# A change to a kernel

A Trainium2 kernel in raw Bass. Each change is traced through the code before it is run; then its result is given, and at the end why.

## The inputs

From the reference program:

~~~python
kernel_name = 'mk_adaln_attn_ffn_d1_seqx_r8_47e517'
~~~

The reference program's inputs, by name, type and shape:

~~~text
x: float32 [4, 256, 256]
fside_BxSxS_0: float32 [4, 256, 256]
cond_512: float32 [4, 64]
L0_cond_w: float32 [256]
L0_cond_u: float32 [256]
L0_attn_W_K: float32 [16, 128, 256]
L0_attn_W_Q: float32 [16, 128, 256]
L0_attn_W_V: float32 [16, 128, 256]
L0_attn_W_O: float32 [256, 2048]
L0_cond2_w: float32 [256]
L0_cond2_u: float32 [256]
L0_ffn_gate_w: float32 [8, 256]
L0_ffn_expert_w: float32 [8, 256, 256]
L0_ffn_expert_b: float32 [8, 256]
~~~

## The kernel

This version passes the check below. Parts that the changes do not touch are left out, as marked.

~~~python
import concourse.bass as bass
import concourse.mybir as mybir
from concourse.alu_op_type import AluOpType as ALU
ACT = mybir.ActivationFunctionType
AX = mybir.AxisListType
F32, F32R, U32 = mybir.dt.float32, mybir.dt.float32r, mybir.dt.uint32
P = 128
B, T, C = 4, 256, 256
TD = 64
H, DH = 16, 128
E = 8
CB = C // P
N = B * T
GROUPS, GH = 4, 4
TT = T // P
SLOT_Q, SLOT_K, SLOT_V, SLOT_O = range(4)
EXPERT_SLOTS = (SLOT_V, SLOT_Q, SLOT_K, SLOT_O)
SCALE = float(DH) ** -0.5
MASKED = -1e10
HUGE = 3.0e38
LIMIT = 30.0
EXP_LIMIT = 10686474581524.463
BLOCKS = [(g, b) for b in range(B) for g in (0, 1)] + [(g, b) for g in (2, 3) for b in range(B)]
UNITS = GH * len(BLOCKS)
LAST_BLOCK = [max(i for i, (g, _) in enumerate(BLOCKS) if g == group) for group in range(GROUPS)]
CONDS = [(b, w) for w in (0, 1) for b in range(B)]
COND_START = (None, None, 5, 13, 21, 29, 37, 45)
COND_DVE, COND_ACT, COND_POOL = (13, 13), (9, 7), (5, 5)
DVE_PLACES = {"min": (-3, "E"), "xd": (0, "M"), "xn": (1, "M"), "gd": (2, "M"), "gn": (3, "M"), "den": (4, "M"),
              "r0": (5, "M"), "r1": (6, "M"), "y": (7, "M")}
ACT_PLACES = {"exps": (-2, "E"), "sxd": (0, "E"), "sxn": (1, "E"), "e1": (2, "E"), "yhi": (7, "E")}
POOL_PLACES = {"ekv": 0, "clamp": 2, "den": 3, "eukv": 4, "num": 5, "y_low": 8}
DVE_FIRST = {"xd": (0, "M"), "xn": (0, "E"), "gd": (1, "M"), "gn": (1, "E"), "den": (2, "M"), "r0": (2, "E"), "r1": (3, "M"), "y": (4, "M")}
ACT_FIRST = {"sxd": (0, "E"), "sxn": (1, "M"), "e1": (1, "E"), "yhi": (4, "E")}
POOL_FIRST = {"ekv": 0, "clamp": 1, "den": 2, "eukv": 3, "num": 4, "y_low": 5}
REFILL = {1: (("qk", 0, 0), ("qk", 1, 1), ("v", 0, 1), ("qk", 2, 2), ("v", 1, 2), ("qk", 3, 3), ("o", 0, 5), ("o", 1, 8)),
          2: (("qk", 0, 25), ("qk", 1, 26), ("v", 0, 26), ("qk", 2, 27), ("v", 1, 27), ("qk", 3, 29), ("o", 0, 32), ("o", 1, 33)),
          3: (("qk", 0, 34), ("qk", 1, 35), ("qk", 2, 37), ("qk", 3, 40), ("v", 0, 41), ("v", 1, 42), ("o", 0, 43), ("o", 1, 45)),
          4: (("v", 0, 48), ("v", 1, 49), ("qk", 0, 50), ("qk", 1, 51), ("qk", 2, 52), ("qk", 3, 53), ("o", 0, 54), ("o", 1, 55))}
SHARES_ACT = (2, 3)
GATE_STEPS = 14
WARM = 5
def cond_base(n, per_kind):
    return sum(per_kind[CONDS[m][1]] for m in range(2 - n % 2, n, 2))
def build(nc, ctx, ap):
    def sb(name, shape, dt):
        return ctx.enter_context(nc.sbuf_tensor(name, shape, dt))
    def sem(name):
        return ctx.enter_context(nc.semaphore(name))
    xT = sb("xT", [P, B, CB, T], F32)
# ... lines 51 to 54 left out
    gate_w = sb("gate_w", [P, CB, E], F32)
    expert_b = sb("expert_b", [E, C], F32)
    identf = sb("identf", [P, P], F32)
    negmask = sb("negmask", [P, 2, P], F32)
    iota = sb("iota", [P, E], F32)
    tf = sb("tf", [P, B], F32)
    tdec = sb("tdec", [P, B], F32)
    tout = sb("tout", [P, B], F32)
    thalf = sb("thalf", [P, B], F32)
    ew = sb("ew", [P, 2, CB], F32)
    decay = sb("decay", [P, 2, CB, B], F32)
    rest = sb("rest", [P, 2, CB, B], F32)
    tiles = sb("tiles", [P, 2, 7, CB, T], F32)
    num2 = sb("num2", [P, B, CB, T], F32)
    y2 = sb("y2", [P, B, CB, T], F32)
    y_hi = sb("y_hi", [P, B, CB, T], F32R)
    y_lo = sb("y_lo", [P, B, CB, T], F32R)
    raw = sb("raw", [P, 4, CB, GH * DH], F32)
    w_hi = sb("w_hi", [P, 2, 4, CB, GH * DH], F32R)
    w_lo = sb("w_lo", [P, 2, 4, CB, GH * DH], F32R)
    qk = sb("qk", [P, 2, 2, 2 * T], F32R)
# ... lines 76 to 86 left out
    logit = sb("logit", [P, TT, E], F32)
# ... lines 88 to 96 left out
    gates = sb("gates", [P, B, TT, E], F32)
    acc = fT
    def ps(name):
        return ctx.enter_context(nc.psum_tensor(name, [P, 512], F32))
    psQK = [ps("psQK0"), ps("psQK1")]
    psV = ps("psV")
    psS = [ps("psS0"), ps("psS1")]
    psT = ps("psT")
    psZ = ps("psZ")
    psO = ps("psO")
    psE = [psQK[1], psS[0], psS[1], psQK[0]]
    psB = [psQK[0], psT, psZ, psO]
    psG = psV
    psL = [psV, psQK[0], psV, psV]
    ts = psO[:, 0:B]
    in_temb, in_wu, in_late = sem("in_temb"), sem("in_wu"), sem("in_late")
    in_f0, in_f1, in_f23, in_x0, in_x1, in_x23 = (sem(f"in_{n}") for n in ("f0", "f1", "f23", "x0", "x1", "x23"))
    raw_v, raw_qk, raw_o = sem("raw_v"), sem("raw_qk"), sem("raw_o")
    consts, const_step, ones_set, tsummed = sem("consts"), sem("const_step"), sem("ones_set"), sem("tsummed")
    pre_dve, pre_act = sem("pre_dve"), sem("pre_act")
# ... lines 117 to 120 left out
    wlo_v, wlo_qk, wlo_o = sem("wlo_v"), sem("wlo_qk"), sem("wlo_o")
    qk_done, qk_hi_done, qk_ready = sem("qk_done"), sem("qk_hi_done"), sem("qk_ready")
    v_done, v_hi_done, v_ready = sem("v_done"), sem("v_hi_done"), sem("v_ready")
    scored, masked, maxed, exped, recipd, shared = (sem(n) for n in ("scored", "masked", "maxed", "exped", "recipd", "shared"))
    turned, pT_hi_done, pT_ready = sem("turned"), sem("pT_hi_done"), sem("pT_ready")
    pv_done, z_hi_done, z_ready = sem("pv_done"), sem("z_hi_done"), sem("z_ready")
    o_done, x_added = sem("o_done"), sem("x_added")
    tanh_done, y2_done, y2hi_done, y2lo_done = (sem(n) for n in ("tanh_done", "y2_done", "y2hi_done", "y2lo_done"))
    logits_done, gate_step, gate_soft, gates_done = (sem(n) for n in ("logits_done", "gate_step", "gate_soft", "gates_done"))
    gT_done, gT_copied, based, base_added = (sem(n) for n in ("gT_done", "gT_copied", "based", "base_added"))
    expert_done, expert_half, expert_read, stored = (sem(n) for n in ("expert_done", "expert_half", "expert_read", "stored"))
    block = ctx.enter_context(nc.Block())
    EK, EUK, EKV, XD, XN, GD, GN = range(7)
    gatesT = tiles[0:E, 0, XD:XN + 1].rearrange("e i c n -> e (i c) n")
    def cols(t, b):
        return t[:, b]
    def halves(bank):
# ... lines 138 to 146 left out
    PARTS = {"qk": GH, "v": 2, "o": 2}
# ... lines 148 to 152 left out
    def _(sp):
        def load_qk(g):
            if g:
                sp.wait_ge(wlo_qk, g * GH)
            sp.dma_start(raw[:, SLOT_Q:SLOT_K + 1], ap["weights"][g, :, SLOT_Q:SLOT_K + 1]).then_inc(raw_qk, 16)
        def load_v(g):
            if g:
                sp.wait_ge(wlo_v, g * 2)
            sp.dma_start(raw[:, SLOT_V], ap["weights"][g, :, SLOT_V]).then_inc(raw_v, 16)
        def load_o(g):
            if g:
                sp.wait_ge(wlo_o, g * 2)
            sp.dma_start(raw[:, SLOT_O], ap["weights"][g, :, SLOT_O]).then_inc(raw_o, 16)
        def load_f(lo, hi, landed):
            sp.dma_start(fT[:, lo:hi], ap["fT"][:, lo:hi]).then_inc(landed, 16)
        def load_x(lo, hi, landed):
            sp.dma_start(xT[:, lo:hi], ap["xT"][:, lo:hi]).then_inc(landed, 16)
# ... lines 170 to 174 left out
        load_f(1, 2, in_f1)
        load_o(0)
        load_x(1, 2, in_x1)
        load_f(2, 4, in_f23)
        load_x(2, 4, in_x23)
        sp.dma_start(gate_w[:], ap["gate_w"]).then_inc(in_late, 16)
        sp.dma_start(expert_b[:], ap["expert_b"]).then_inc(in_late, 16)
        for g in range(1, GROUPS + 1):
            load_v(g)
            load_qk(g)
            load_o(g)
# ... lines 186 to 203 left out
        def refill(kind, g, part):
            hi, lo = {"v": (whi_v, wlo_v), "qk": (whi_qk, wlo_qk), "o": (whi_o, wlo_o)}[kind]
            pool.wait_ge(hi, g * PARTS[kind] + part + 1)
            pool.tensor_tensor(w_view(w_lo[:, g % 2], kind, part), w_view(raw, kind, part),
                               w_view(w_hi[:, g % 2], kind, part).bitcast(F32), ALU.subtract).then_inc(lo, 1)
# ... lines 209 to 243 left out
        def at(u, f, *args):
            work.setdefault(u, []).append((f, args))
# ... lines 246 to 268 left out
    def _(act):
        def refill(kind, g, part):
            landed, hi = {"v": (raw_v, whi_v), "qk": (raw_qk, whi_qk), "o": (raw_o, whi_o)}[kind]
            act.wait_ge(landed, g * 16 + 16)
            if g > 1:
                freed, per_block = {"v": (v_done, TT), "qk": (qk_done, GH), "o": (o_done, CB)}[kind]
                act.wait_ge(freed, per_block * (LAST_BLOCK[g - 2] + 1))
            act.activation(w_view(w_hi[:, g % 2], kind, part), w_view(raw, kind, part), ACT.Copy).then_inc(hi, 1)
        def scaled(x, w, c, b):
            return act.activation(x[:, 0:T - 1], x[:, 0:T - 1], ACT.Copy, scale=rest[:, w, c, b:b + 1])
# ... lines 279 to 287 left out
        act.activation(f_ek, t0[:, EK], ACT.Exp).then_inc(f_act, 1)
        for c in range(CB):
            act.activation(f_euk[:, c], fT[:, 0, c], ACT.Exp, bias=wu[:, 1, c:c + 1]).then_inc(f_act, 1)
        act.wait_ge(pre_dve, 9)
        for c in range(CB):
            act.wait_ge(f_dve, 2 + c)
            scaled(f_xd[c], 0, c, 0).then_inc(f_act, 1)
        for c in range(CB):
            act.wait_ge(f_dve, 5 + c)
            scaled(f_xn[c], 0, c, 0).then_inc(f_act, 1)
        act.wait_ge(in_x0, 16)
        act.activation(f_e1, cols(xT, 0), ACT.Exp, scale=-1.0).then_inc(f_act, 1)
        act.wait_ge(f_act, 8)
        act.activation(f_e1, f_e1, ACT.Copy, bias=1.0).then_inc(f_act, 1)
        for h in range(GH):
            refill("qk", 0, h)
        for part in range(2):
            refill("v", 0, part)
        def cond(n):
            b, w = CONDS[n]
            k, d0, a0, p0 = n % 2, cond_base(n, COND_DVE), cond_base(n, COND_ACT), cond_base(n, COND_POOL)
            t = tiles[:, k]
            def exps():
                act.wait_ge(c_dve[k], d0 + 1)
                act.activation(t[:, EK], t[:, EK], ACT.Exp).then_inc(c_act[k], 1)
                for c in range(CB):
                    act.activation(t[:, EUK, c], fT[:, b, c], ACT.Exp,
                                   bias=wu[:, 2 * w + 1, c:c + 1]).then_inc(c_act[k], 1)
            def sxd():
                for c in range(CB):
                    act.wait_ge(c_dve[k], d0 + 2 + c)
                    scaled(t[:, XD, c], w, c, b).then_inc(c_act[k], 1)
            def sxn():
                for c in range(CB):
                    act.wait_ge(c_dve[k], d0 + 4 + c)
                    scaled(t[:, XN, c], w, c, b).then_inc(c_act[k], 1)
            def e1():
                act.wait_ge(landed_x(b), 16)
                act.wait_ge(c_dve[k], d0 + 3)
                act.wait_ge(c_pool[k], p0 + 1)
                act.activation(t[:, EK], cols(xT, b), ACT.Exp, scale=-1.0).then_inc(c_act[k], 1)
                act.wait_ge(c_act[k], a0 + 8)
                act.activation(t[:, EK], t[:, EK], ACT.Copy, bias=1.0).then_inc(c_act[k], 1)
            def yhi():
                act.wait_ge(c_dve[k], d0 + 13)
                act.activation(cols(y_hi, b), t[:, XN], ACT.Copy).then_inc(yhi_done, 1)
            return {"exps": exps, "sxd": sxd, "sxn": sxn, "e1": e1, "yhi": yhi}
# ... lines 335 to 344 left out
        def base_copy(b):
            act.wait_ge(based, b + 1)
            if b == 0:
                act.wait_ge(c_dve[1], cond_base(7, COND_DVE) + COND_DVE[1])
            act.activation(acc[:, b], psB[b][:].rearrange("p (t n) -> p t n", t=TT),
                           ACT.Copy).then_inc(base_added, 1)
        def gate_exp(b):
            act.wait_ge(gate_step, b * GATE_STEPS + 4)
            act.activation(gexp[:], gap[:], ACT.Exp).then_inc(gate_soft, 1)
        def gates_copy(b):
            act.wait_ge(gT_done, b + 1)
            act.activation(gatesT[:, b], psG[0:E, T // 2:T // 2 + T], ACT.Copy).then_inc(gT_copied, 1)
        def qk_high(u):
            act.wait_ge(qk_done, u + 1)
            if u > 1:
                act.wait_ge(scored, u - 1)
            act.activation(qk_hi[:, u % 2], psQK[u % 2][:], ACT.Copy).then_inc(qk_hi_done, 1)
        def v_high(i, t):
            act.wait_ge(v_done, TT * i + t + 1)
            if i > 1:
                act.wait_ge(pv_done, GH * (i - 1))
            act.activation(v_hi[:, i % 2, t], psV[:], ACT.Copy).then_inc(v_hi_done, 1)
        def exps(u):
            k = u % 2
            for n, (q, lo, hi) in enumerate(((1, P, 3 * P), (0, 0, P))):
                act.wait_ge(maxed, 2 * u + n + 1)
                ins = act.activation(prob[:, k, lo:hi], prob[:, k, lo:hi], ACT.Exp, scale=-1.0,
                                     bias=ntop[:, k, q:q + 1], accum_out=ssum[:, k, q:q + 1])
            ins.then_inc(exped, 1)
# ... lines 374 to 378 left out
        def pT_high(u):
            act.wait_ge(turned, u + 1)
            if u > 1:
                act.wait_ge(pv_done, u - 1)
            act.activation(pT[:, u % 2, 0, P:4 * P], psT[:, 0:3 * P], ACT.Copy).then_inc(pT_hi_done, 1)
        def z_high(u):
            i, h = u // GH, u % GH
            act.wait_ge(pv_done, u + 1)
            if i > 1:
                act.wait_ge(o_done, CB * (i - 1))
            act.activation(z_hi[:, i % 2, h], psZ[:, 0:T], ACT.Copy).then_inc(z_hi_done, 1)
        work = {}
        def at(u, place, f, *args):
            work.setdefault((u, place), []).append((f, args))
# ... lines 393 to 399 left out
                at(u, "M" if u % GH < TT and g > 1 else "E", refill, kind, g, part)
        at(56, "E", tanh, 0)
        at(57, "E", y2_high, 0)
        at(59, "E", gate_exp, 0)
        at(60, "E", tanh, 1)
        at(61, "E", y2_high, 1)
        at(62, "E", gate_exp, 1)
        at(62, "E", gates_copy, 0)
        at(63, "E", gates_copy, 1)
        at(63, "E", base_copy, 0)
        def do(u, place):
            for f, args in work.get((u, place), ()):
                f(*args)
        for c in range(CB):
            act.wait_ge(f_dve, 18 + 4 * c)
            act.activation(y_hi[:, 0, c], f_xn[c], ACT.Copy).then_inc(f_act, 1)
        for part in range(2):
            refill("o", 0, part)
        qk_high(0)
        qk_high(1)
        v_high(0, 0)
        cond(1)["exps"]()
        for u in range(UNITS):
            i, h = u // GH, u % GH
            exps(u)
# ... lines 425 to 450 left out
    def _(dve):
# ... lines 452 to 464 left out
        def forward(out, x, w, c, b):
            return dve.tensor_tensor_scan(out, dec(w, c, b), x, 0.0, ALU.mult, ALU.add)
        def backward(out, x, w, c, b):
            return dve.tensor_tensor_scan(out[:, ::-1], dec(w, c, b), x[:, ::-1], 0.0, ALU.mult, ALU.add)
        dve.wait_ge(pre_dve, 5)
        dve.wait_ge(f_act, 1)
        for c in range(CB):
            forward(f_xd[c], f_ek[:, c], 0, c, 0).then_inc(f_dve, 1)
        dve.tensor_tensor(f_ekv, f_ek, cols(fT, 0), ALU.mult).then_inc(f_dve, 1)
        for c in range(CB):
            dve.tensor_scalar(decay[:, 1, c], tdec[:], ew[:, 1, c:c + 1], None, ALU.mult).then_inc(pre_dve, 1)
        dve.wait_ge(pre_dve, 7)
        dve.tensor_scalar(rest[:], decay[:], -1.0, 1.0, ALU.mult, ALU.add).then_inc(pre_dve, 1)
        dve.wait_ge(pre_dve, 8)
        dve.scalar_tensor_tensor(rest[:], decay[:], 1.0, rest[:], ALU.add, ALU.mult).then_inc(pre_dve, 1)
        dve.wait_ge(f_dve, 4)
        for c in range(CB):
            forward(f_xn[c], f_ekv[:, c], 0, c, 0).then_inc(f_dve, 1)
# ... lines 483 to 485 left out
        dve.wait_ge(f_act, 3)
        dve.scalar_tensor_tensor(f_eukv, f_euk, EXP_LIMIT, cols(fT, 0), ALU.min, ALU.mult).then_inc(f_dve, 1)
        for c in range(CB):
            dve.wait_ge(f_act, 6 + c)
            backward(t0[:, GN, c], f_xn[c], 0, c, 0).then_inc(f_dve, 1)
        dve.tensor_scalar(tout[:], tf[:], 0.2, 0.8, ALU.mult, ALU.add).then_inc(pre_dve, 1)
        for c in range(CB):
            dve.wait_ge(f_dve, 7 + c)
            dve.scalar_tensor_tensor(f_xd[c], f_euk[:, c], EXP_LIMIT, t0[:, GD, c], ALU.min, ALU.add).then_inc(f_dve, 1)
        dve.wait_ge(pre_dve, 10)
        dve.tensor_scalar(thalf[:], tout[:], 0.5, None, ALU.mult).then_inc(pre_dve, 1)
        dve.wait_ge(f_act, 9)
        for c in range(CB):
            dve.wait_ge(f_dve, 12 + c)
            dve.scalar_tensor_tensor(f_xd[c], f_xd[c], 1e-8, f_e1[:, c], ALU.max, ALU.mult).then_inc(f_dve, 1)
        def first_y(c):
            dve.tensor_tensor(f_xn[c], f_eukv[:, c], t0[:, GN, c], ALU.add).then_inc(f_dve, 1)
            dve.wait_ge(f_dve, 17 + 4 * c)
            dve.scalar_tensor_tensor(f_xn[c], f_xn[c], tout[:, 0:1], t0[:, GD, c], ALU.mult, ALU.mult).then_inc(f_dve, 1)
        def first_y_low(c):
            dve.wait_ge(f_act, 10 + c)
            dve.tensor_tensor(y_lo[:, 0, c], f_xn[c], y_hi[:, 0, c].bitcast(F32), ALU.subtract).then_inc(f_dve, 1)
        def cond(n):
            b, w = CONDS[n]
            k, d0, a0, p0 = n % 2, cond_base(n, COND_DVE), cond_base(n, COND_ACT), cond_base(n, COND_POOL)
            t, f = tiles[:, k], cols(fT, b)
            def clamp():
                dve.wait_ge(landed_f(b), 16)
                if n == 2:
                    dve.wait_ge(f_dve, 23)
                if n > 2:
                    dve.wait_ge(c_dve[k], d0)
                    dve.wait_ge(c_act[k], a0)
                    dve.wait_ge(c_pool[k], p0)
                    if CONDS[n - 2][1] == 0:
                        dve.wait_ge(yhi_done, CONDS[n - 2][0])
                        dve.wait_ge(ylo_done, CONDS[n - 2][0])
                dve.tensor_scalar(t[:, EK], f, LIMIT, None, ALU.min).then_inc(c_dve[k], 1)
            def xd():
                dve.wait_ge(c_act[k], a0 + 1)
                for c in range(CB):
                    forward(t[:, XD, c], t[:, EK, c], w, c, b).then_inc(c_dve[k], 1)
            def xn():
                dve.wait_ge(c_pool[k], p0 + 1)
                for c in range(CB):
                    forward(t[:, XN, c], t[:, EKV, c], w, c, b).then_inc(c_dve[k], 1)
            def gd():
                for c in range(CB):
                    dve.wait_ge(c_act[k], a0 + 4 + c)
                    backward(t[:, GD, c], t[:, XD, c], w, c, b).then_inc(c_dve[k], 1)
            def gn():
                for c in range(CB):
                    dve.wait_ge(c_act[k], a0 + 6 + c)
                    backward(t[:, GN, c], t[:, XN, c], w, c, b).then_inc(c_dve[k], 1)
            def den():
                dve.wait_ge(c_pool[k], p0 + 3)
                if w == 0:
                    dve.wait_ge(c_act[k], a0 + 9)
                    dve.scalar_tensor_tensor(t[:, XD], t[:, XD], 1e-8, t[:, EK], ALU.max, ALU.mult).then_inc(c_dve[k], 1)
                else:
                    dve.tensor_scalar(t[:, XD], t[:, XD], 1e-8, None, ALU.max).then_inc(c_dve[k], 1)
            def recip(c):
                dve.wait_ge(c_dve[k], d0 + 10)
                dve.reciprocal(t[:, GD, c], t[:, XD, c]).then_inc(c_dve[k], 1)
            def y():
                dve.wait_ge(c_pool[k], p0 + 5)
                dve.wait_ge(c_dve[k], d0 + 12)
                if w == 0:
                    dve.scalar_tensor_tensor(t[:, XN], t[:, XN], tout[:, b:b + 1], t[:, GD], ALU.mult, ALU.mult).then_inc(c_dve[k], 1)
                else:
                    dve.scalar_tensor_tensor(cols(num2, b), t[:, XN], thalf[:, b:b + 1], t[:, GD], ALU.mult, ALU.mult).then_inc(c_dve[k], 1)
            return {"min": clamp, "xd": xd, "xn": xn, "gd": gd, "gn": gn, "den": den,
                    "r0": lambda: recip(0), "r1": lambda: recip(1), "y": y}
# ... lines 559 to 577 left out
        def qk_low(u):
            dve.wait_ge(qk_hi_done, u + 1)
            dve.tensor_tensor(qk_lo[:, u % 2], psQK[u % 2][:], qk_hi[:, u % 2].bitcast(F32), ALU.subtract).then_inc(qk_ready, 1)
# ... lines 581 to 597 left out
        def gate_first(b):
            n = b * GATE_STEPS
            dve.wait_ge(logits_done, b + 1)
            if b:
                dve.wait_ge(gates_done, b)
            dve.tensor_copy(logit[:].rearrange("p t e -> p (t e)"), psL[b][:, b * TT * E:(b + 1) * TT * E]).then_inc(gate_step, 1)
            dve.wait_ge(gate_step, n + 1)
            for t in range(TT):
                dve.max(best[:, t], logit[:, t]).then_inc(gate_step, 1)
            dve.wait_ge(gate_step, n + 3)
            dve.tensor_tensor(gap[:], best[:, :, 1], best[:, :, 0], ALU.subtract).then_inc(gate_step, 1)
# ... lines 609 to 626 left out
        def add_experts(j):
# ... lines 628 to 633 left out
            else:
                dve.wait_ge(base_added, b + 1)
            for e in range(2):
                part, g = psE[j % 4][:, e * C:(e + 1) * C], gates[:, b, t, 2 * slot + e:2 * slot + e + 1]
                if e:
                    dve.wait_ge(expert_half, j + 1)
                dve.scalar_tensor_tensor(a, part, g, a, ALU.mult, ALU.add).then_inc(expert_read if e else expert_half, 1)
        work = {}
        def at(u, place, f, *args):
            work.setdefault((u, place), []).append((f, args))
        for n in range(1, len(CONDS)):
# ... lines 645 to 647 left out
        for i in range(len(BLOCKS) - 2):
            at(GH * (i + 2), "M", add_output, i)
        at(57, "M", y2_last, 0)
        at(59, "M", gate_first, 0)
        at(60, "E", gate_last, 0)
        at(61, "M", y2_last, 1)
        at(62, "M", gate_first, 1)
        at(62, "E", gate_last, 1)
        at(63, "E", add_experts, 0)
        def do(u, place):
            for f, args in work.get((u, place), ()):
                f(*args)
        dve.wait_ge(f_dve, 14)
        dve.reciprocal(t0[:, GD, 0], f_xd[0]).then_inc(f_dve, 1)
        first_y(0)
        dve.wait_ge(f_dve, 15)
        dve.reciprocal(t0[:, GD, 1], f_xd[1]).then_inc(f_dve, 1)
        first_y_low(0)
        first_y(1)
        first_y_low(1)
        cond(1)["min"]()
        dve.wait_ge(consts, 3 + E)
        qk_low(0)
        qk_low(1)
# ... lines 672 to 708 left out
    def _(pe):
        def three(out, pairs, first=True, last=True):
            n = len(pairs)
            for k, ((ah, al), (bh, bl)) in enumerate(pairs):
                pe.matmul(out, ah, bh, start=first and k == 0, stop=False)
                pe.matmul(out, ah, bl, start=False, stop=False)
                ins = pe.matmul(out, al, bh, start=False, stop=last and k == n - 1)
            return ins
        def both(hi, lo, *index):
            return hi[index], lo[index]
        ALL = slice(None)
        def y_waits(b):
            if b == 0:
                pe.wait_ge(f_dve, 23)
            else:
                pe.wait_ge(ylo_done, b)
        def project_qk_half(u, c):
            (g, b), h = BLOCKS[u // GH], u % GH
            for j, slot in enumerate((SLOT_Q, SLOT_K)):
                ins = three(psQK[u % 2][:, j * T:(j + 1) * T],
                            [(both(w_hi, w_lo, ALL, g % 2, slot, c, slice(h * DH, (h + 1) * DH)),
                              both(y_hi, y_lo, ALL, b, c))], c == j == 0, c == j == CB - 1)
            return ins
        def project_qk(u):
            (g, b), h = BLOCKS[u // GH], u % GH
            pe.wait_ge(wlo_qk, g * GH + h + 1)
            y_waits(b)
            pe.wait_ge(qk_ready, u - 1)
            for c in range(CB):
                ins = project_qk_half(u, c)
            ins.then_inc(qk_done, 1)
        def project_v(i, t):
            g, b = BLOCKS[i]
            pe.wait_ge(wlo_v, 2 * (g + 1))
            y_waits(b)
            if TT * i + t:
                pe.wait_ge(v_ready, TT * i + t)
            if i == len(BLOCKS) - 1:
                pe.wait_ge(gate_step, 1)
            three(psV[:], [(both(y_hi, y_lo, ALL, b, c, slice(t * P, (t + 1) * P)),
                            both(w_hi, w_lo, ALL, g % 2, SLOT_V, c)) for c in range(CB)]).then_inc(v_done, 1)
        def scores(u):
            k = u % 2
            pe.wait_ge(qk_ready, u + 1)
            if u > 1:
                pe.wait_ge(maxed, 2 * (u - 1))
            for q, part in enumerate((qk_hi, qk_lo)):
                pe.matmul(psS[k][:, 0:T], part[:, k, 0:P], qk[:, k, :, T:T + P], start=q == 0, stop=q == 1)
            three(psS[k][:, T:2 * T], [(both(qk_hi, qk_lo, ALL, k, slice(P, T)),
                                        both(qk_hi, qk_lo, ALL, k, slice(T, 2 * T)))]).then_inc(scored, 1)
        def turn(u):
            pe.wait_ge(shared, u + 1)
            if u:
                pe.wait_ge(pT_ready, u)
            for n, c in enumerate((2, 0, 1)):
                ins = pe.transpose(psT[:, n * P:(n + 1) * P], prob[:, u % 2, c * P:(c + 1) * P], identf[:])
            ins.then_inc(turned, 1)
        def values(u):
            i, h, k = u // GH, u % GH, u % 2
            pe.wait_ge(pT_ready, u + 1)
            pe.wait_ge(v_ready, TT * (i + 1))
            if u:
                pe.wait_ge(z_ready, u)
            three(psZ[:, 0:T],
                  [(both(v_hi, v_lo, ALL, i % 2, kb, slice(h * DH, (h + 1) * DH)),
                    (pT[:, k, 0, (1 - kb) * T:(2 - kb) * T], pT[:, k, 1, (1 - kb) * T:(2 - kb) * T]))
                   for kb in range(TT)]).then_inc(pv_done, 1)
        def output(i, c):
            g = BLOCKS[i][0]
            pe.wait_ge(wlo_o, 2 * (g + 1))
            pe.wait_ge(z_ready, GH * (i + 1))
            if i:
                pe.wait_ge(x_added, i)
            o_hi, o_lo = (t[:, g % 2, SLOT_O].rearrange("p c n -> p (c n)").rearrange("p (h n) -> p h n", h=GH) for t in (w_hi, w_lo))
            three(psO[:, c * T:(c + 1) * T], [(both(o_hi, o_lo, ALL, h, slice(c * P, (c + 1) * P)),
                                               both(z_hi, z_lo, ALL, i % 2, h)) for h in range(GH)]).then_inc(o_done, 1)
        def logits(b):
            bank = psL[b]
            if b == 0:
                pe.wait_ge(in_late, 32)
                pe.wait_ge(v_ready, TT * (len(BLOCKS) - 1))
            elif b == 1:
                pe.wait_ge(qk_ready, UNITS - 1)
            elif b == 2:
                pe.wait_ge(gT_copied, 2)
            else:
                pe.wait_ge(gate_step, 2 * GATE_STEPS + 1)
            pe.wait_ge(y2_done, b + 1)
            for t in range(TT):
                o = (b * TT + t) * E
                for c in range(CB):
                    ins = pe.matmul(bank[:, o:o + E], y2[:, b, c, t * P:(t + 1) * P], gate_w[:, c], start=c == 0, stop=c == CB - 1)
            ins.then_inc(logits_done, 1)
        def gates_turn(b):
            pe.wait_ge(gates_done, b + 1)
            if b == 0:
                pe.wait_ge(v_ready, TT * len(BLOCKS))
            elif b == 1:
                pe.wait_ge(gT_copied, 1)
            elif b == 2:
                pe.wait_ge(gate_step, 3 * GATE_STEPS + 1)
            else:
                pe.wait_ge(gT_copied, 3)
            for t in range(TT):
                ins = pe.transpose(psG[0:E, (t + 1) * P:(t + 2) * P], gates[:, b, t], identf[:])
            ins.then_inc(gT_done, 1)
        def base(b):
            out = psB[b]
            if b == 0:
                pe.wait_ge(gate_step, GATE_STEPS + 1)
            elif b == 1:
                pe.wait_ge(pT_ready, UNITS)
            elif b == 2:
                pe.wait_ge(z_ready, UNITS)
            pe.wait_ge(x_added, 13 + b)
            pe.wait_ge(gT_copied, b + 1)
            for t in range(TT):
                for c in range(CB):
                    pe.matmul(out[:, t * C + c * P:t * C + (c + 1) * P], xT[:, b, c, t * P:(t + 1) * P], identf[:],
                              start=t == 0 and c == 0, stop=False, is_transpose=True)
            for t in range(TT):
                ins = pe.matmul(out[:, t * C:(t + 1) * C], gatesT[:, b, t * P:(t + 1) * P], expert_b[:],
                                start=False, stop=t == TT - 1)
            ins.then_inc(based, 1)
        def experts(j):
            b, slot, t = j // 8, j // TT % 4, j % TT
            if j > 3:
                pe.wait_ge(expert_read, j - 3)
            elif j == 0:
                pe.wait_ge(qk_ready, UNITS)
                pe.wait_ge(wlo_v, 2 * (GROUPS + 1))
                pe.wait_ge(wlo_qk, (GROUPS + 1) * GH)
                pe.wait_ge(wlo_o, 2 * (GROUPS + 1))
            elif j == 3:
                pe.wait_ge(base_added, 1)
            else:
                pe.wait_ge(maxed, 2 * (UNITS + j - 2))
            pe.wait_ge(y2lo_done, b + 1)
            three(psE[j % 4][:], [(both(y_hi, y_lo, ALL, b, c, slice(t * P, (t + 1) * P)),
                                   both(w_hi, w_lo, ALL, GROUPS % 2, EXPERT_SLOTS[slot], c)) for c in range(CB)]).then_inc(expert_done, 1)
        pe.wait_ge(ones_set, 1)
        pe.wait_ge(in_temb, 16)
        pe.matmul(ts, ones[:], temb[:], start=True, stop=True).then_inc(tsummed, 1)
# ... lines 852 to 857 left out
        pe.wait_ge(f_dve, 20)
        project_qk_half(0, 0)
        project_qk_half(1, 0)
        y_waits(0)
        project_qk_half(0, 1).then_inc(qk_done, 1)
        project_qk_half(1, 1).then_inc(qk_done, 1)
        project_v(0, 0)
        for u in range(UNITS):
            i, h = u // GH, u % GH
            scores(u)
            if h < TT and u:
                project_v(i, h)
            if u == UNITS - 2:
                logits(1)
            if u + 2 < UNITS:
                project_qk(u + 2)
            if u > 1:
                values(u - 2)
            if u:
                turn(u - 1)
            if h >= TT and i:
                output(i - 1, h - TT)
            if u == UNITS - 6:
                logits(0)
            if u == UNITS - 2:
                experts(0)
                gates_turn(0)
            if u == UNITS - 1:
                gates_turn(1)
                base(0)
                experts(1)
        experts(2)
        values(UNITS - 2)
        turn(UNITS - 1)
        experts(3)
        values(UNITS - 1)
        experts(4)
        experts(5)
        for c in range(CB):
            output(len(BLOCKS) - 1, c)
        logits(2)
        base(1)
        late = {8: [(logits, 3)], 9: [(gates_turn, 2)], 10: [(base, 2)], 12: [(gates_turn, 3)], 13: [(base, 3)]}
        for j in range(6, 8 * B):
            experts(j)
            for f, b in late.get(j, ()):
                f(b)
    return None
def lay_out(inputs):
    import numpy as np
    def channels_first(a):
        return np.ascontiguousarray(a.reshape(B, T, CB, P).transpose(3, 0, 2, 1))
    def by_channel(a):
        return a.reshape(a.shape[0], CB, P).transpose(2, 1, 0)
    weights = np.empty((GROUPS + 1, P, 4, CB, GH * DH), np.float32)
    for slot, name in ((SLOT_Q, "L0_attn_W_Q"), (SLOT_K, "L0_attn_W_K"), (SLOT_V, "L0_attn_W_V")):
        w = inputs[name]
        for g in range(GROUPS):
            weights[g, :, slot] = by_channel(w[g * GH:(g + 1) * GH].reshape(GH * DH, C))
    wo = inputs["L0_attn_W_O"].reshape(C, GROUPS, GH, DH).transpose(1, 3, 2, 0)
    weights[:GROUPS, :, SLOT_O] = wo.reshape(GROUPS, P, CB, GH * DH)
    we = inputs["L0_ffn_expert_w"].reshape(4, 2, CB, P, C).transpose(0, 3, 2, 1, 4)
    for k, slot in enumerate(EXPERT_SLOTS):
        weights[GROUPS, :, slot] = we[k].reshape(P, CB, GH * DH)
    wu = np.stack([inputs[n].reshape(CB, P).T for n in ("L0_cond_w", "L0_cond_u", "L0_cond2_w", "L0_cond2_u")], 1)
    return {
        "xT": channels_first(inputs["x"]),
        "fT": channels_first(inputs["fside_BxSxS_0"]),
        "temb": np.ascontiguousarray(inputs["cond_512"].T),
        "wu": np.ascontiguousarray(wu),
        "weights": weights,
        "gate_w": np.ascontiguousarray(by_channel(inputs["L0_ffn_gate_w"])),
        "expert_b": np.ascontiguousarray(inputs["L0_ffn_expert_b"]),
    }
def kernel(**inputs):
# ... lines 933 to 938 left out
    aps = {n: nc.dram_tensor("in_" + n, a.shape, F32, kind="ExternalInput").ap() for n, a in arrays.items()}
    aps["out"] = nc.dram_tensor("out", (N, C), F32, kind="ExternalOutput").ap()
# ... lines 941 to 945 left out
~~~

## The check

Each version is built for the chip and then run in the instruction-level simulator with its race detector on. The run must end, and the outputs must be finite and agree with the reference within bounds. A version can fail by a data race, a semaphore race, a deadlock, NaN or inf, wrong values, a read of memory that it has not written, or a refusal by the build. The simulator fills memory that was never written with NaN and refuses most reads of bytes that still belong to an earlier tile.

## Change 1, to the kernel above

~~~diff
--- before.py
+++ after.py
@@ -29,16 +29,18 @@
 DVE_PLACES = {"min": (-3, "E"), "xd": (0, "M"), "xn": (1, "M"), "gd": (2, "M"), "gn": (3, "M"), "den": (4, "M"),
               "r0": (5, "M"), "r1": (6, "M"), "y": (7, "M")}
 ACT_PLACES = {"exps": (-2, "E"), "sxd": (0, "E"), "sxn": (1, "E"), "e1": (2, "E"), "yhi": (7, "E")}
-POOL_PLACES = {"ekv": 0, "clamp": 2, "den": 3, "eukv": 4, "num": 5, "y_low": 8}
+POOL_PLACES = {"ekv": -1, "clamp": 2, "den": 3, "eukv": 4, "num": 5, "y_low": 8}
 DVE_FIRST = {"xd": (0, "M"), "xn": (0, "E"), "gd": (1, "M"), "gn": (1, "E"), "den": (2, "M"), "r0": (2, "E"), "r1": (3, "M"), "y": (4, "M")}
 ACT_FIRST = {"sxd": (0, "E"), "sxn": (1, "M"), "e1": (1, "E"), "yhi": (4, "E")}
 POOL_FIRST = {"ekv": 0, "clamp": 1, "den": 2, "eukv": 3, "num": 4, "y_low": 5}
-REFILL = {1: (("qk", 0, 0), ("qk", 1, 1), ("v", 0, 1), ("qk", 2, 2), ("v", 1, 2), ("qk", 3, 3), ("o", 0, 5), ("o", 1, 8)),
+REFILL = {1: (("qk", 0, -1), ("qk", 1, 0), ("v", 0, 1), ("qk", 2, 2), ("v", 1, 2), ("qk", 3, 3), ("o", 0, 5), ("o", 1, 8)),
           2: (("qk", 0, 25), ("qk", 1, 26), ("v", 0, 26), ("qk", 2, 27), ("v", 1, 27), ("qk", 3, 29), ("o", 0, 32), ("o", 1, 33)),
           3: (("qk", 0, 34), ("qk", 1, 35), ("qk", 2, 37), ("qk", 3, 40), ("v", 0, 41), ("v", 1, 42), ("o", 0, 43), ("o", 1, 45)),
           4: (("v", 0, 48), ("v", 1, 49), ("qk", 0, 50), ("qk", 1, 51), ("qk", 2, 52), ("qk", 3, 53), ("o", 0, 54), ("o", 1, 55))}
 SHARES_ACT = (2, 3)
 GATE_STEPS = 14
+LOGITS_AT = {57: 0, 61: 1}
+GATES_AT = {58: 0, 63: 1}
 WARM = 5
 def cond_base(n, per_kind):
     return sum(per_kind[CONDS[m][1]] for m in range(2 - n % 2, n, 2))
@@ -104,10 +106,10 @@
     psT = ps("psT")
     psZ = ps("psZ")
     psO = ps("psO")
-    psE = [psQK[1], psS[0], psS[1], psQK[0]]
-    psB = [psQK[0], psT, psZ, psO]
-    psG = psV
-    psL = [psV, psQK[0], psV, psV]
+    psE = [psQK[0], psQK[1], psS[0], psS[1]]
+    psB = psV
+    psG = psZ[0:E, T:2 * T]
+    psL = psT[:, 3 * P:3 * P + TT * E]
     ts = psO[:, 0:B]
     in_temb, in_wu, in_late = sem("in_temb"), sem("in_wu"), sem("in_late")
     in_f0, in_f1, in_f23, in_x0, in_x1, in_x23 = (sem(f"in_{n}") for n in ("f0", "f1", "f23", "x0", "x1", "x23"))
@@ -129,6 +131,7 @@
     logits_done, gate_step, gate_soft, gates_done = (sem(n) for n in ("logits_done", "gate_step", "gate_soft", "gates_done"))
     gT_done, gT_copied, based, base_added = (sem(n) for n in ("gT_done", "gT_copied", "based", "base_added"))
     expert_done, expert_half, expert_read, stored = (sem(n) for n in ("expert_done", "expert_half", "expert_read", "stored"))
+    last_half = sem("last_half")
     block = ctx.enter_context(nc.Block())
     EK, EUK, EKV, XD, XN, GD, GN = range(7)
     gatesT = tiles[0:E, 0, XD:XN + 1].rearrange("e i c n -> e (i c) n")
@@ -175,11 +178,14 @@
         load_f(1, 2, in_f1)
         load_o(0)
         load_x(1, 2, in_x1)
+        load_qk(1)
+        load_v(1)
         load_f(2, 4, in_f23)
+        load_o(1)
         load_x(2, 4, in_x23)
         sp.dma_start(gate_w[:], ap["gate_w"]).then_inc(in_late, 16)
         sp.dma_start(expert_b[:], ap["expert_b"]).then_inc(in_late, 16)
-        for g in range(1, GROUPS + 1):
+        for g in range(2, GROUPS + 1):
             load_v(g)
             load_qk(g)
             load_o(g)
@@ -288,19 +294,24 @@
         act.activation(f_ek, t0[:, EK], ACT.Exp).then_inc(f_act, 1)
         for c in range(CB):
             act.activation(f_euk[:, c], fT[:, 0, c], ACT.Exp, bias=wu[:, 1, c:c + 1]).then_inc(f_act, 1)
-        act.wait_ge(pre_dve, 9)
+        act.wait_ge(pre_dve, 2)
+        act.activation(tout[:], tf[:], ACT.Copy, scale=0.2, bias=0.8).then_inc(pre_act, 1)
+        act.activation(thalf[:], tf[:], ACT.Copy, scale=0.1, bias=0.4).then_inc(pre_act, 1)
+        act.wait_ge(pre_dve, 7)
         for c in range(CB):
             act.wait_ge(f_dve, 2 + c)
             scaled(f_xd[c], 0, c, 0).then_inc(f_act, 1)
         for c in range(CB):
             act.wait_ge(f_dve, 5 + c)
             scaled(f_xn[c], 0, c, 0).then_inc(f_act, 1)
+        refill("qk", 0, 0)
+        refill("qk", 0, 1)
         act.wait_ge(in_x0, 16)
         act.activation(f_e1, cols(xT, 0), ACT.Exp, scale=-1.0).then_inc(f_act, 1)
         act.wait_ge(f_act, 8)
         act.activation(f_e1, f_e1, ACT.Copy, bias=1.0).then_inc(f_act, 1)
-        for h in range(GH):
-            refill("qk", 0, h)
+        refill("qk", 0, 2)
+        refill("qk", 0, 3)
         for part in range(2):
             refill("v", 0, part)
         def cond(n):
@@ -346,14 +357,16 @@
             act.wait_ge(based, b + 1)
             if b == 0:
                 act.wait_ge(c_dve[1], cond_base(7, COND_DVE) + COND_DVE[1])
-            act.activation(acc[:, b], psB[b][:].rearrange("p (t n) -> p t n", t=TT),
+            act.activation(acc[:, b], psB[:].rearrange("p (t n) -> p t n", t=TT),
                            ACT.Copy).then_inc(base_added, 1)
         def gate_exp(b):
             act.wait_ge(gate_step, b * GATE_STEPS + 4)
             act.activation(gexp[:], gap[:], ACT.Exp).then_inc(gate_soft, 1)
         def gates_copy(b):
             act.wait_ge(gT_done, b + 1)
-            act.activation(gatesT[:, b], psG[0:E, T // 2:T // 2 + T], ACT.Copy).then_inc(gT_copied, 1)
+            if b < 2:
+                act.wait_ge(pv_done, [u for u in GATES_AT if GATES_AT[u] == b][0] + 1)
+            act.activation(gatesT[:, b], psG, ACT.Copy).then_inc(gT_copied, 1)
         def qk_high(u):
             act.wait_ge(qk_done, u + 1)
             if u > 1:
@@ -383,6 +396,8 @@
             act.activation(pT[:, u % 2, 0, P:4 * P], psT[:, 0:3 * P], ACT.Copy).then_inc(pT_hi_done, 1)
         def z_high(u):
             i, h = u // GH, u % GH
+            if u in GATES_AT:
+                gates_copy(GATES_AT[u])
             act.wait_ge(pv_done, u + 1)
             if i > 1:
                 act.wait_ge(o_done, CB * (i - 1))
@@ -400,25 +415,27 @@
                 at(u, "M" if u % GH < TT and g > 1 else "E", refill, kind, g, part)
         at(56, "E", tanh, 0)
         at(57, "E", y2_high, 0)
-        at(59, "E", gate_exp, 0)
+        at(59, "M", gate_exp, 0)
         at(60, "E", tanh, 1)
         at(61, "E", y2_high, 1)
-        at(62, "E", gate_exp, 1)
-        at(62, "E", gates_copy, 0)
-        at(63, "E", gates_copy, 1)
-        at(63, "E", base_copy, 0)
+        at(63, "M", gate_exp, 1)
+        at(62, "E", base_copy, 0)
         def do(u, place):
             for f, args in work.get((u, place), ()):
                 f(*args)
-        for c in range(CB):
+        def first_y_high(c):
             act.wait_ge(f_dve, 18 + 4 * c)
             act.activation(y_hi[:, 0, c], f_xn[c], ACT.Copy).then_inc(f_act, 1)
+        first_y_high(0)
         for part in range(2):
             refill("o", 0, part)
+        first_y_high(1)
         qk_high(0)
         qk_high(1)
+        cond(1)["exps"]()
         v_high(0, 0)
-        cond(1)["exps"]()
+        act.wait_ge(pre_dve, 11)
+        do(-1, "E")
         for u in range(UNITS):
             i, h = u // GH, u % GH
             exps(u)
@@ -471,12 +488,11 @@
         for c in range(CB):
             forward(f_xd[c], f_ek[:, c], 0, c, 0).then_inc(f_dve, 1)
         dve.tensor_tensor(f_ekv, f_ek, cols(fT, 0), ALU.mult).then_inc(f_dve, 1)
-        for c in range(CB):
-            dve.tensor_scalar(decay[:, 1, c], tdec[:], ew[:, 1, c:c + 1], None, ALU.mult).then_inc(pre_dve, 1)
-        dve.wait_ge(pre_dve, 7)
-        dve.tensor_scalar(rest[:], decay[:], -1.0, 1.0, ALU.mult, ALU.add).then_inc(pre_dve, 1)
-        dve.wait_ge(pre_dve, 8)
-        dve.scalar_tensor_tensor(rest[:], decay[:], 1.0, rest[:], ALU.add, ALU.mult).then_inc(pre_dve, 1)
+        def rests(w):
+            dve.tensor_scalar(rest[:, w], decay[:, w], -1.0, 1.0, ALU.mult, ALU.add).then_inc(pre_dve, 1)
+            dve.wait_ge(pre_dve, 6 + 4 * w)
+            dve.scalar_tensor_tensor(rest[:, w], decay[:, w], 1.0, rest[:, w], ALU.add, ALU.mult).then_inc(pre_dve, 1)
+        rests(0)
         dve.wait_ge(f_dve, 4)
         for c in range(CB):
             forward(f_xn[c], f_ekv[:, c], 0, c, 0).then_inc(f_dve, 1)
@@ -488,12 +504,9 @@
         for c in range(CB):
             dve.wait_ge(f_act, 6 + c)
             backward(t0[:, GN, c], f_xn[c], 0, c, 0).then_inc(f_dve, 1)
-        dve.tensor_scalar(tout[:], tf[:], 0.2, 0.8, ALU.mult, ALU.add).then_inc(pre_dve, 1)
         for c in range(CB):
             dve.wait_ge(f_dve, 7 + c)
             dve.scalar_tensor_tensor(f_xd[c], f_euk[:, c], EXP_LIMIT, t0[:, GD, c], ALU.min, ALU.add).then_inc(f_dve, 1)
-        dve.wait_ge(pre_dve, 10)
-        dve.tensor_scalar(thalf[:], tout[:], 0.5, None, ALU.mult).then_inc(pre_dve, 1)
         dve.wait_ge(f_act, 9)
         for c in range(CB):
             dve.wait_ge(f_dve, 12 + c)
@@ -600,7 +613,7 @@
             dve.wait_ge(logits_done, b + 1)
             if b:
                 dve.wait_ge(gates_done, b)
-            dve.tensor_copy(logit[:].rearrange("p t e -> p (t e)"), psL[b][:, b * TT * E:(b + 1) * TT * E]).then_inc(gate_step, 1)
+            dve.tensor_copy(logit[:].rearrange("p t e -> p (t e)"), psL).then_inc(gate_step, 1)
             dve.wait_ge(gate_step, n + 1)
             for t in range(TT):
                 dve.max(best[:, t], logit[:, t]).then_inc(gate_step, 1)
@@ -634,9 +647,11 @@
             else:
                 dve.wait_ge(base_added, b + 1)
             for e in range(2):
-                part, g = psE[j % 4][:, e * C:(e + 1) * C], gates[:, b, t, 2 * slot + e:2 * slot + e + 1]
+                part, g = (psB[:, 0:C] if e and j == 8 * B - 1 else psE[j % 4][:, e * C:(e + 1) * C]), gates[:, b, t, 2 * slot + e:2 * slot + e + 1]
                 if e:
                     dve.wait_ge(expert_half, j + 1)
+                if e and j == 8 * B - 1:
+                    dve.wait_ge(last_half, 1)
                 dve.scalar_tensor_tensor(a, part, g, a, ALU.mult, ALU.add).then_inc(expert_read if e else expert_half, 1)
         work = {}
         def at(u, place, f, *args):
@@ -648,15 +663,16 @@
         for i in range(len(BLOCKS) - 2):
             at(GH * (i + 2), "M", add_output, i)
         at(57, "M", y2_last, 0)
-        at(59, "M", gate_first, 0)
-        at(60, "E", gate_last, 0)
+        at(58, "E", gate_first, 0)
+        at(59, "E", gate_last, 0)
         at(61, "M", y2_last, 1)
-        at(62, "M", gate_first, 1)
-        at(62, "E", gate_last, 1)
+        at(62, "E", gate_first, 1)
+        at(63, "E", gate_last, 1)
         at(63, "E", add_experts, 0)
         def do(u, place):
             for f, args in work.get((u, place), ()):
                 f(*args)
+        dve.wait_ge(pre_act, 5)
         dve.wait_ge(f_dve, 14)
         dve.reciprocal(t0[:, GD, 0], f_xd[0]).then_inc(f_dve, 1)
         first_y(0)
@@ -664,8 +680,12 @@
         dve.reciprocal(t0[:, GD, 1], f_xd[1]).then_inc(f_dve, 1)
         first_y_low(0)
         first_y(1)
+        cond(1)["min"]()
+        for c in range(CB):
+            dve.tensor_scalar(decay[:, 1, c], tdec[:], ew[:, 1, c:c + 1], None, ALU.mult).then_inc(pre_dve, 1)
         first_y_low(1)
-        cond(1)["min"]()
+        dve.wait_ge(pre_dve, 9)
+        rests(1)
         dve.wait_ge(consts, 3 + E)
         qk_low(0)
         qk_low(1)
@@ -737,16 +757,18 @@
             for c in range(CB):
                 ins = project_qk_half(u, c)
             ins.then_inc(qk_done, 1)
+        def project_v_half(i, t, c):
+            g, b = BLOCKS[i]
+            return three(psV[:], [(both(y_hi, y_lo, ALL, b, c, slice(t * P, (t + 1) * P)),
+                                   both(w_hi, w_lo, ALL, g % 2, SLOT_V, c))], c == 0, c == CB - 1)
         def project_v(i, t):
             g, b = BLOCKS[i]
             pe.wait_ge(wlo_v, 2 * (g + 1))
             y_waits(b)
-            if TT * i + t:
-                pe.wait_ge(v_ready, TT * i + t)
-            if i == len(BLOCKS) - 1:
-                pe.wait_ge(gate_step, 1)
-            three(psV[:], [(both(y_hi, y_lo, ALL, b, c, slice(t * P, (t + 1) * P)),
-                            both(w_hi, w_lo, ALL, g % 2, SLOT_V, c)) for c in range(CB)]).then_inc(v_done, 1)
+            pe.wait_ge(v_ready, TT * i + t)
+            for c in range(CB):
+                ins = project_v_half(i, t, c)
+            ins.then_inc(v_done, 1)
         def scores(u):
             k = u % 2
             pe.wait_ge(qk_ready, u + 1)
@@ -760,6 +782,10 @@
             pe.wait_ge(shared, u + 1)
             if u:
                 pe.wait_ge(pT_ready, u)
+            if u - 1 in LOGITS_AT:
+                pe.wait_ge(gate_step, LOGITS_AT[u - 1] * GATE_STEPS + 1)
+            if u in LOGITS_AT:
+                logits(LOGITS_AT[u])
             for n, c in enumerate((2, 0, 1)):
                 ins = pe.transpose(psT[:, n * P:(n + 1) * P], prob[:, u % 2, c * P:(c + 1) * P], identf[:])
             ins.then_inc(turned, 1)
@@ -769,6 +795,8 @@
             pe.wait_ge(v_ready, TT * (i + 1))
             if u:
                 pe.wait_ge(z_ready, u)
+            if u in GATES_AT:
+                gates_turn(GATES_AT[u])
             three(psZ[:, 0:T],
                   [(both(v_hi, v_lo, ALL, i % 2, kb, slice(h * DH, (h + 1) * DH)),
                     (pT[:, k, 0, (1 - kb) * T:(2 - kb) * T], pT[:, k, 1, (1 - kb) * T:(2 - kb) * T]))
@@ -783,69 +811,65 @@
             three(psO[:, c * T:(c + 1) * T], [(both(o_hi, o_lo, ALL, h, slice(c * P, (c + 1) * P)),
                                                both(z_hi, z_lo, ALL, i % 2, h)) for h in range(GH)]).then_inc(o_done, 1)
         def logits(b):
-            bank = psL[b]
             if b == 0:
                 pe.wait_ge(in_late, 32)
-                pe.wait_ge(v_ready, TT * (len(BLOCKS) - 1))
-            elif b == 1:
-                pe.wait_ge(qk_ready, UNITS - 1)
             elif b == 2:
-                pe.wait_ge(gT_copied, 2)
-            else:
+                pe.wait_ge(pT_ready, UNITS)
+            elif b == 3:
                 pe.wait_ge(gate_step, 2 * GATE_STEPS + 1)
             pe.wait_ge(y2_done, b + 1)
             for t in range(TT):
-                o = (b * TT + t) * E
                 for c in range(CB):
-                    ins = pe.matmul(bank[:, o:o + E], y2[:, b, c, t * P:(t + 1) * P], gate_w[:, c], start=c == 0, stop=c == CB - 1)
+                    ins = pe.matmul(psL[:, t * E:(t + 1) * E], y2[:, b, c, t * P:(t + 1) * P], gate_w[:, c], start=c == 0, stop=c == CB - 1)
             ins.then_inc(logits_done, 1)
         def gates_turn(b):
             pe.wait_ge(gates_done, b + 1)
-            if b == 0:
-                pe.wait_ge(v_ready, TT * len(BLOCKS))
-            elif b == 1:
-                pe.wait_ge(gT_copied, 1)
-            elif b == 2:
-                pe.wait_ge(gate_step, 3 * GATE_STEPS + 1)
-            else:
-                pe.wait_ge(gT_copied, 3)
+            if b == 2:
+                pe.wait_ge(z_ready, UNITS)
+            if b:
+                pe.wait_ge(gT_copied, b)
             for t in range(TT):
-                ins = pe.transpose(psG[0:E, (t + 1) * P:(t + 2) * P], gates[:, b, t], identf[:])
+                ins = pe.transpose(psG[:, t * P:(t + 1) * P], gates[:, b, t], identf[:])
             ins.then_inc(gT_done, 1)
         def base(b):
-            out = psB[b]
-            if b == 0:
-                pe.wait_ge(gate_step, GATE_STEPS + 1)
-            elif b == 1:
-                pe.wait_ge(pT_ready, UNITS)
-            elif b == 2:
-                pe.wait_ge(z_ready, UNITS)
+            if b:
+                pe.wait_ge(base_added, b)
+            else:
+                pe.wait_ge(v_ready, TT * len(BLOCKS))
             pe.wait_ge(x_added, 13 + b)
             pe.wait_ge(gT_copied, b + 1)
             for t in range(TT):
                 for c in range(CB):
-                    pe.matmul(out[:, t * C + c * P:t * C + (c + 1) * P], xT[:, b, c, t * P:(t + 1) * P], identf[:],
+                    pe.matmul(psB[:, t * C + c * P:t * C + (c + 1) * P], xT[:, b, c, t * P:(t + 1) * P], identf[:],
                               start=t == 0 and c == 0, stop=False, is_transpose=True)
             for t in range(TT):
-                ins = pe.matmul(out[:, t * C:(t + 1) * C], gatesT[:, b, t * P:(t + 1) * P], expert_b[:],
+                ins = pe.matmul(psB[:, t * C:(t + 1) * C], gatesT[:, b, t * P:(t + 1) * P], expert_b[:],
                                 start=False, stop=t == TT - 1)
             ins.then_inc(based, 1)
-        def experts(j):
-            b, slot, t = j // 8, j // TT % 4, j % TT
+        def expert_waits(j):
             if j > 3:
                 pe.wait_ge(expert_read, j - 3)
-            elif j == 0:
-                pe.wait_ge(qk_ready, UNITS)
+            elif j < 2:
+                pe.wait_ge(qk_ready, UNITS - 1 + j)
+            else:
+                pe.wait_ge(maxed, 2 * (UNITS - 3 + j))
+            if j == 0:
                 pe.wait_ge(wlo_v, 2 * (GROUPS + 1))
                 pe.wait_ge(wlo_qk, (GROUPS + 1) * GH)
                 pe.wait_ge(wlo_o, 2 * (GROUPS + 1))
-            elif j == 3:
-                pe.wait_ge(base_added, 1)
-            else:
-                pe.wait_ge(maxed, 2 * (UNITS + j - 2))
-            pe.wait_ge(y2lo_done, b + 1)
-            three(psE[j % 4][:], [(both(y_hi, y_lo, ALL, b, c, slice(t * P, (t + 1) * P)),
-                                   both(w_hi, w_lo, ALL, GROUPS % 2, EXPERT_SLOTS[slot], c)) for c in range(CB)]).then_inc(expert_done, 1)
+            pe.wait_ge(y2lo_done, j // 8 + 1)
+        def expert_cols(j, out, cols):
+            b, slot, t = j // 8, j // TT % 4, j % TT
+            return three(out, [(both(y_hi, y_lo, ALL, b, c, slice(t * P, (t + 1) * P)),
+                                                both(w_hi, w_lo, ALL, GROUPS % 2, EXPERT_SLOTS[slot], c, cols)) for c in range(CB)])
+        def experts(j):
+            expert_waits(j)
+            expert_cols(j, psE[j % 4][:], ALL).then_inc(expert_done, 1)
+        def experts_by_halves(j):
+            expert_waits(j)
+            expert_cols(j, psE[j % 4][:, 0:C], slice(0, C)).then_inc(expert_done, 1)
+            pe.wait_ge(base_added, B)
+            expert_cols(j, psB[:, 0:C], slice(C, 2 * C)).then_inc(last_half, 1)
         pe.wait_ge(ones_set, 1)
         pe.wait_ge(in_temb, 16)
         pe.matmul(ts, ones[:], temb[:], start=True, stop=True).then_inc(tsummed, 1)
@@ -858,50 +882,50 @@
         pe.wait_ge(f_dve, 20)
         project_qk_half(0, 0)
         project_qk_half(1, 0)
+        pe.wait_ge(wlo_v, 2)
+        project_v_half(0, 0, 0)
         y_waits(0)
         project_qk_half(0, 1).then_inc(qk_done, 1)
         project_qk_half(1, 1).then_inc(qk_done, 1)
-        project_v(0, 0)
+        project_v_half(0, 0, 1).then_inc(v_done, 1)
         for u in range(UNITS):
             i, h = u // GH, u % GH
             scores(u)
             if h < TT and u:
                 project_v(i, h)
             if u == UNITS - 2:
-                logits(1)
+                experts(0)
             if u + 2 < UNITS:
                 project_qk(u + 2)
             if u > 1:
                 values(u - 2)
             if u:
                 turn(u - 1)
+            if u == UNITS - 2:
+                experts(1)
+            if u == UNITS - 1:
+                experts(2)
             if h >= TT and i:
                 output(i - 1, h - TT)
-            if u == UNITS - 6:
-                logits(0)
             if u == UNITS - 2:
-                experts(0)
-                gates_turn(0)
-            if u == UNITS - 1:
-                gates_turn(1)
                 base(0)
-                experts(1)
-        experts(2)
+        experts(3)
         values(UNITS - 2)
         turn(UNITS - 1)
-        experts(3)
+        experts(4)
         values(UNITS - 1)
-        experts(4)
         experts(5)
         for c in range(CB):
             output(len(BLOCKS) - 1, c)
+        base(1)
+        experts(6)
         logits(2)
-        base(1)
         late = {8: [(logits, 3)], 9: [(gates_turn, 2)], 10: [(base, 2)], 12: [(gates_turn, 3)], 13: [(base, 3)]}
-        for j in range(6, 8 * B):
+        for j in range(7, 8 * B - 1):
             experts(j)
             for f, b in late.get(j, ()):
                 f(b)
+        experts_by_halves(8 * B - 1)
     return None
 def lay_out(inputs):
     import numpy as np
~~~

### Trace

1. Hunks in order.
 - Tables: Pool `ekv` goes to -1, the first two group 1 `qk` refills move earlier, and `LOGITS_AT` and `GATES_AT` are new.
 - Banks: `psE` becomes QK0, QK1, S0, S1; `psB` is `psV`; `psG` is `psZ[0:8,256:512]`; `psL` is `psT[:,384:400]`.
 - `last_half` is new. SP loads group 1 earlier.
 - ACT prologue: `tout`/`thalf` move here, two refills move, `first_y_high` is split, and `do(-1,"E")` is added.
 - ACT `base_copy`, `gates_copy` and `z_high`, and their places.
 - DVE: `rests(w)`, `psL`, the last half of `add_experts`, places, prologue order.
 - PE: `project_v_half`, `turn`, `values`, `logits`, `gates_turn`, `base`, expert functions and order.

2. `pre_dve` counts. DVE waits 5, then `rests(0)` gives 6, waits 6 + 4*0 = 6, and gives 7. ACT waits 7 before `scaled(...,0,...)`, which reads only `rest[:,0]`. Later two decays give 8 and 9, `wait_ge(pre_dve, 9)`, then 10, a wait for 6 + 4 = 10, then 11. ACT waits 11 before the unit loop. w = 1 starts at n = 4, so `rest[:,1]` and `decay[:,1]` exist by then. Each same-engine read after write has its wait.

3. `tout` and `thalf`. 0.1*tf + 0.4 equals half of 0.2*tf + 0.8. ACT waits `pre_dve` 2 and DVE waits `pre_act` 5 before `first_y`. The increments that make `tf` ready at 2, and three earlier `pre_act` increments, sit in omitted lines. The wait covers both writes if that count is three; no printed line contradicts it.

4. `f_act`/`f_dve`. ACT reaches 9 after `f_e1`. DVE: reciprocal 16, `first_y(0)` 17 and 18, reciprocal 19. ACT waits 18 and gives 10; `first_y_low(0)` waits 10 and gives 20. `first_y(1)` gives 21 and 22; ACT waits 22 and gives 11; `first_y_low(1)` gives 23. `cond(1)["min"]` now precedes that last wait and raises only `c_dve[1]`. ACT's `exps` of cond 1 waits for it after `qk_high(1)`, with no cycle.

5. Early V half. PE waits `f_dve` 20 (y_hi and y_lo, c = 0) and `wlo_v` 2, then opens `psV` with start. The QK groups are in other banks, so their starts cannot clear its bits. The c = 1 half follows `y_waits(0)` with start False. Both V refills on ACT precede `first_y_high`, so `wlo_v` does not depend on PE's projections. Pool's prologue is omitted.

6. Could SP block for ever? `load_qk(1)` waits `wlo_qk` 4, `load_v(1)` waits `wlo_v` 2, `load_o(1)` waits `wlo_o` 2. These need ACT's group 0 refills, whose inputs are f0, x0 and the group 0 weights. f1 and x1 are already issued; f23 is first needed by cond 2 at unit 2. That closes the cycle question.

7. Unit -1. ACT puts `refill("qk",1,0)` under (-1,"E") and `do(-1,"E")` runs it. Pool's placement of refills is left out. If Pool used the same key and its loop began at 0, the low half would never be made. The printed lines do not decide this; Pool's `y_low` at 8 against ACT's `yhi` at 7 shows a one-unit lag elsewhere.

8. Pool `ekv` one unit earlier: cond 3 starts at 13, so `ekv` is at 12. Same-parity cond 1 is finished. Cond 2 ends at 13 but counts on `c_pool[0]`. ACT's `exps` is at -2. The counts keep their order.

9. Logits in `psT`. `turn(57)`, at PE unit 58, waits `pT_ready` 57, runs `logits(0)`, then transposes into columns 0:384. Could DVE read `psL` while those transposes write the same bank? `gate_first(0)` is at (58,"E"). `turned` 58 leads through `pT_high` to `pT_low(57)`; whether that precedes "E" on DVE is in omitted lines. The next turn waits `gate_step` 1. For b = 1, `turn(61)` and `turn(62)` use `gate_step` 15. Clearing bits leaves data intact, by the Trainium skill on PSUM, so the later transposes do not spoil the logits.

10. Gates in `psZ`. `values(58)`, PE unit 60, waits `z_ready` 58, then turns gates 0 into columns 256:512, then writes 0:256. `gates_copy(0)` waits `pv_done` 59, so PE has left the bank. `values(59)` waits `z_ready` 59, which follows `z_high(58)` behind that copy; ScalarE is strict FIFO by the Trainium skill. `gates_done` 1 comes from DVE (59,"E"), fed by `gate_exp` at ACT (59,"M") and `gate_first` at (58,"E"): no cycle. For b = 1, `values(63)` needs (63,"E") and (63,"M"), then `pv_done` 64.

11. `base(0)` at PE unit 62 waits `v_ready` 32, `x_added` 13 (block 12, added at 56) and `gT_copied` 1. `base_copy(0)` at (62,"E") frees DVE's `add_experts(0)`. The `base_added` waits 1, 2, 3 keep each next base off `psV` until it is copied.

12. Expert banks. j = 0 on QK0 waits `qk_ready` 63 (unit 62). j = 1 on QK1 waits 64. j = 2 on S0 waits `maxed` 2*63 = 126, unit 62. j = 3 on S1 waits 128. `experts(4)` waits `expert_read` 1, made in DVE's loop at (63,"E"), so placing it before `values(63)` is safe.

13. `experts(6)` now precedes `logits(2)` and waits `expert_read` 3. Were DVE's omitted epilogue to run `gate_first(2)` before `add_experts(2)`, a cycle would form. The epilogue is not printed.

14. Last job, j = 31. It waits `expert_read` 28, writes `psS1[:,0:256]` and raises `expert_done`. It then waits `base_added` 4, writes `psV[:,0:256]` and raises `last_half`. DVE reads the second half only after `last_half` 1. The first-half read meets PE in a different bank. Columns 256:512 of the weight match e = 1.

15. Weighing. No printed line yields a fault. Riskiest is the `psL` read beside the transposes in one bank; the next turn's `gate_step` wait closes its far side and the chain behind `pT_low` its near side. Remaining doubt is with the omitted Pool placement and DVE epilogue, where a deadlock would be the failure. A pass is the forecast.

Verdict before the run: it passes the check (chance of passing: 80 in 100).

### Result

The version passed the check. It also gave the right result on a Trainium2 chip.

## Why change 1 passed

A near version failed with a data race:

~~~text
PsumBankConflict: PSUM bank conflict (core 0): DVE READ(psS1) and the earlier PE WRITE(psS1) both use PSUM bank 4, partitions 0-31, and nothing orders them: the earlier instruction is PE instruction #2497 and engine DVE is only synchronized with PE instructions through #2491.
Prior Instruction I-6680 :  PE Matmult out=[dt.float32@psS1_set+256:[[512, 128], [1, 256]]] in=[dt.float32r@w_hi_set+3840:[[8192, 128], [1, 256]], dt.float32r@y_lo_set+1920:[[2048, 128], [1, 128]]] start_tensor_calc=False stop_tensor_calc=True tile_size=(128, 128) tile_position=(0, 0)  update:S[last_half]++1
[cut]
~~~

From that version to this one:

~~~diff
--- before.py
+++ after.py
@@ -648,5 +648,5 @@
                 dve.wait_ge(base_added, b + 1)
             for e in range(2):
-                part, g = psE[j % 4][:, e * C:(e + 1) * C], gates[:, b, t, 2 * slot + e:2 * slot + e + 1]
+                part, g = (psB[:, 0:C] if e and j == 8 * B - 1 else psE[j % 4][:, e * C:(e + 1) * C]), gates[:, b, t, 2 * slot + e:2 * slot + e + 1]
                 if e:
                     dve.wait_ge(expert_half, j + 1)
@@ -859,15 +859,16 @@
                 pe.wait_ge(wlo_o, 2 * (GROUPS + 1))
             pe.wait_ge(y2lo_done, j // 8 + 1)
-        def expert_cols(j, cols):
+        def expert_cols(j, out, cols):
             b, slot, t = j // 8, j // TT % 4, j % TT
-            return three(psE[j % 4][:, cols], [(both(y_hi, y_lo, ALL, b, c, slice(t * P, (t + 1) * P)),
+            return three(out, [(both(y_hi, y_lo, ALL, b, c, slice(t * P, (t + 1) * P)),
                                                 both(w_hi, w_lo, ALL, GROUPS % 2, EXPERT_SLOTS[slot], c, cols)) for c in range(CB)])
         def experts(j):
             expert_waits(j)
-            expert_cols(j, ALL).then_inc(expert_done, 1)
+            expert_cols(j, psE[j % 4][:], ALL).then_inc(expert_done, 1)
         def experts_by_halves(j):
             expert_waits(j)
-            expert_cols(j, slice(0, C)).then_inc(expert_done, 1)
-            expert_cols(j, slice(C, 2 * C)).then_inc(last_half, 1)
+            expert_cols(j, psE[j % 4][:, 0:C], slice(0, C)).then_inc(expert_done, 1)
+            pe.wait_ge(base_added, B)
+            expert_cols(j, psB[:, 0:C], slice(C, 2 * C)).then_inc(last_half, 1)
         pe.wait_ge(ones_set, 1)
         pe.wait_ge(in_temb, 16)
~~~

The tightest place is the last expert job, `experts_by_halves(8 * B - 1)`. After the first half raises `expert_done`, DVE may read `psE[3]`, which is `psS1`, columns 0:256, while PE is still issuing the second half. In the near version that second half was `expert_cols(j, slice(C, 2 * C))`, into the same `psS1`.

The message shows this: PE instruction #2497 writes `psS1_set+256` with `update:S[last_half]++1`, and DVE is ordered only through #2491. The gap of six is the second half's 3 × 2 matmuls, so #2491 is likely the one that raised `expert_done`. The DVE instruction is not named; it is likely the first-half read.

The rule, from the message and the Trainium skill's PSUM page: two engines must be ordered per bank and quadrant, and disjoint columns do not help.

This version sends the second half to `psB[:, 0:C]`, in `psV`, and DVE reads it there after `dve.wait_ge(last_half, 1)`. `pe.wait_ge(base_added, B)` holds PE until ACT's fourth `base_copy` has read `psV`. What happens without that wait was not run.

The trace in hindsight. The forecast was right. Step 14 decided it: it put the first-half read and PE in different banks and quoted `base_added` 4 and `last_half` 1. Step 15 ranked the `psL` read as riskiest, while the near run failed at the place of step 14.

Step 9 is false in "`turn(61)` and `turn(62)` use `gate_step` 15": of the two, `if u - 1 in LOGITS_AT` is met only by `turn(62)`, with 1 * 14 + 1 = 15; `turn(61)` issues `logits(1)` and has no `gate_step` wait.

Steps 3, 5, 7, 9 and 13 left points on omitted lines. The pass settles them for this build: the `pre_act` count, Pool's prologue and its unit -1 refill, the `pT_low` order, and the DVE epilogue, with no deadlock or race.

To carry over. When a PSUM result is signalled in halves so that another engine can read the first half early, check that the second half's writes go to another bank or quadrant, or wait for that read, and that a new bank's last reader is waited for.
